# A change to a kernel

A Trainium2 kernel in raw Bass for eight cores. Each change is traced through the code before it is run; then its result is given, and at the end why.

## The inputs

From the reference program:

~~~python
kernel_name = 'mk_seq_postln_d1_jaxref_1024_2b0b7f'
~~~

The reference program's inputs, by name, type and shape, before any split over the cores:

~~~text
L0_attn_x: float32 [4, 4096, 1024]
L0_attn_W_in: float32 [1024, 3072]
L0_attn_b_in: float32 [3072]
L0_attn_k0: float32 [1, 1024, 128]
L0_attn_k1: float32 [1, 1024, 128]
L0_attn_gamma: float32 [1024]
L0_attn_beta: float32 [1024]
L0_attn_W_out: float32 [1024, 1024]
L0_attn_b_out: float32 [1024]
L0_ffn_norm1_w: float32 [1024]
L0_ffn_w1: float32 [4096, 1024]
L0_ffn_act_scale: float32 [1]
L0_ffn_act_bias: float32 [1]
L0_ffn_norm2_w: float32 [4096]
L0_ffn_w2: float32 [1024, 4096]
~~~

## The kernel

This version passes the check below. Parts that the changes do not touch are left out, as marked.

~~~python
import numpy as np
import ml_dtypes
import concourse.bass as bass
import concourse.mybir as mybir
from concourse.bass_utils import run_bass_kernel_spmd
F32 = mybir.dt.float32
BF16 = mybir.dt.bfloat16
F16 = mybir.dt.float16
F8 = mybir.dt.float8e4
OP = mybir.AluOpType
ACT = mybir.ActivationFunctionType
AX = mybir.AxisListType.X
BFnp = ml_dtypes.bfloat16
D = 1024
OPROJ = 3072
HID = 4096
KS = 128
TILE = 128
NHALO = 2
NT = 16
NALL = NHALO + NT
NWELEM = float(HID * D)
LEAD = 8
def _host_consts():
    t = np.arange(256)[:, None]
    f = np.arange(128)[None, :]
    turn = t * (f + 0.5)
    def wrap(p):
        p = np.mod(p, 256.0)
        p = np.where(p >= 128.0, p - 256.0, p)
        return np.where(p == -128.0, 0.0, p)
    cosp, sinp = wrap(turn + 64.0), wrap(turn + 128.0)
    blocks = [cosp[:128], sinp[:128], cosp[128:], sinp[128:],
              cosp[128:].T, sinp[128:].T, np.eye(128)]
    return {"phase": np.concatenate(blocks, axis=1).astype(BFnp)}
class Arena:
    def __init__(self, nc):
        self.nc = nc
        self.base = (nc.sbuf_base + 31) // 32 * 32
        self.total = nc.sbuf_top - self.base
        self.cur = 0
    def alloc(self, name, shape, dtype):
        per_part = int(np.prod(shape[1:])) * mybir.dt.size(dtype)
        off = (self.cur + 31) // 32 * 32
        self.cur = off + per_part
        assert self.cur <= self.total, \
            f"SBUF arena overflow at {name}: {self.cur} > {self.total}"
        return self.nc.alloc_sbuf_tensor_at(name, shape, dtype,
                                            offset=self.base + off)
def build_nc():
    nc = bass.Bass("TRN2", target_bir_lowering=False)
    def din(name, shape, dtype=F32):
        return nc.dram_tensor(name, shape, dtype, kind="ExternalInput").ap()
    x_own = din("x_own", [NT * TILE, D])
    x_halo = din("x_halo", [NHALO * TILE, D])
    hm = din("hm", [128, NHALO])
    W_in = din("W_in", [D, OPROJ])
    b_in = din("b_in", [1, OPROJ])
    kT_d = [din("k0_t", [KS, D]), din("k1_t", [KS, D])]
    gamma_t = din("gamma_t", [128, 8])
    beta_t = din("beta_t", [128, 8])
    W_out = din("W_out", [D, D])
    b_out = din("b_out", [1, D])
    nw1_r = din("nw1_r", [1, D])
    w1_t = din("w1_t", [D, HID])
    as_i = din("as_i", [1, 1])
    ab_i = din("ab_i", [1, 1])
    nw2_r = din("nw2_r", [1, HID])
    w2_t = din("w2_t", [HID, D])
    phase_d = din("c_phase", [128, 896], BF16)
    out_d = nc.dram_tensor("out", [NT * TILE, D], F32, kind="ExternalOutput").ap()
    sc_w2 = nc.dram_tensor("sc_w2", [128, 16 * D], F8, kind="Internal").ap()
    sc_nw2 = nc.dram_tensor("sc_nw2", [1, HID], BF16, kind="Internal").ap()
    sc_xp = nc.dram_tensor("sc_xp", [NT * TILE, D], BF16, kind="Internal").ap()
    ar = Arena(nc)
    A = ar.alloc
    ones_sq = A("ones_sq", [128, 128], F32)
    ones_row = A("ones_row", [1, 128], BF16)
    trig = A("trig", [128, 7 * 128], BF16)
    ident = A("ident", [128, 128], BF16)
    hm_s = A("hm_s", [128, NHALO], F32)
    gamma_s = A("gamma_s", [128, 8], F32)
    beta_s = A("beta_s", [128, 8], F32)
    cc = A("cc", [128, 4], F32)
    asab = A("asab", [128, 2], F32)
    wsum = [A(f"wsum{i}", [128, 32], F32) for i in range(2)]
    wq = [A(f"wq{i}", [128, 4], F32) for i in range(2)]
    ln = {p: A("ln" + p, [128, 5 * NALL], F32) for p in "12"}
    stat = A("stat", [128, 8 * NT], F32)
    ch = A("ch", [128, 8 * 2 * NT], F32)
    mv3 = A("mv3", [128, 8 * NT], F32)
    bnst = A("bnst", [128, 24], F32)
    ss2 = A("ss2", [128, 4 * NT], F32)
    am2 = A("am2", [128, 4 * NT], F32)
    ar.cur = (ar.cur + 31) // 32 * 32
    o_wq1 = ar.cur
    wq1 = A("wq1", [128, 8 * HID], F8)
    o_wg = ar.cur
    Wg = [A(f"Wg{g}", [128, 8 * D], BF16) for g in range(3)]
    o_wo = ar.cur
    Wo = A("Wo", [128, 8 * D], BF16)
    o_kt = ar.cur
    Ktab = [[A(f"K{k}{n}", [128, D], BF16) for n in "CI"] for k in range(2)]
    o_rows = ar.cur
    brow = [A(f"brow{g}", [128, D], BF16) for g in range(3)]
    bo = A("bo", [128, D], BF16)
    o_xr = ar.cur
    xr_own = [A(f"xr{i}", [128, D], F32) for i in range(6)]
    o_xn = ar.cur
    xn = [A(f"xn{i}", [128, D], BF16) for i in range(2)]
    v_own = [A(f"v{i}", [128, D], BF16) for i in range(3)]
    o_xnT = ar.cur
    xnT_own = [A(f"xnT{i}", [128, D], BF16) for i in range(4)]
    o_x1 = ar.cur
    x1_b = A("x1b", [128, D], BF16)
    y1 = [A(f"y1_{i}", [128, D], BF16) for i in range(3)]
    x2_b = A("x2b", [128, D], BF16)
    Pb = [A(f"Pb{i}", [128, D], BF16) for i in range(4)]
    y2 = A("y2", [128, D], BF16)
    y2T = A("y2T", [128, D], BF16)
    xpo = A("xpo", [128, D], BF16)
    lnj = A("lnj", [128, D], F8)
    kept_w = [A(f"kept{i}", [128, D], F8) for i in range(2)]
    o_stg = ar.cur
    stg = [A(f"stg{i}", [128, 1024], F32) for i in range(5)]
# ... lines 126 to 136 left out
    ar.cur = o_wg
    wq2a = A("wq2a", [128, 16 * D], F8)
    wq2b = A("wq2b", [128, 16 * D], F8)
    t2f = [A(f"t2f{i}", [128, D], F32) for i in range(4)]
    ar.cur = o_kt
# ... lines 142 to 146 left out
    xp_t = [None] + [A(f"xp{i}", [128, D], BF16) for i in (1, 2)]
    out_t = [A(f"outb{i}", [128, D], F32) for i in range(2)]
    t1 = A("t1", [128, D], F32)
    xq1 = A("xq1", [128, D], BF16)
    xp_t[0] = A("xp0", [128, D], BF16)
    xq1T = [A(f"xq1T{i}", [128, D], BF16) for i in range(2)]
    ar.cur = o_xn
    nw2r = A("nw2r", [128, HID], BF16)
    sqj = A("sqj", [128, D], BF16)
    ar.cur = o_xnT
    xq2T = [A(f"xq2T{i}", [128, D], BF16) for i in range(4)]
    ar.cur = o_x1
    q16 = [A(f"q16{i}", [128, D], F16) for i in range(2)]
    xq2o = [A(f"xq2o{i}", [128, D], BF16) for i in range(4)]
    def xr_b(j):
        return xr_head[j] if j < 3 else xr_own[(j - 3) % 6]
    def v_b(j):
        return v_head[j] if j < 5 else v_own[(j - 5) % 3]
    def xnT_b(j):
        return xnT_head[j] if j < 5 else xnT_own[(j - 5) % 4]
    from contextlib import ExitStack
    ctx = ExitStack()
    ps = [ctx.enter_context(nc.psum_tensor(f"ps{i}", [128, 1024], F32)) for i in range(4)]
    psT = [p.bitcast(BF16) for p in ps]
    def sem(name):
        return ctx.enter_context(nc.semaphore(name))
    def sems(name, n):
        return [sem(f"{name}{i}") for i in range(n)]
    from concourse.hw_specs import get_activation_tables
    sin_set = exp_set = None
    for _i, _funcs in enumerate(get_activation_tables(nc.m.arch).values()):
        fs = set(_funcs)
        if sin_set is None and ACT.Sin in fs:
            sin_set = _i
        if exp_set is None and {ACT.Identity, ACT.Square, ACT.Relu, ACT.Abs, ACT.Sign,
                                ACT.Ln, ACT.Exp}.issubset(fs):
            exp_set = _i
    MAGIC = 12582912.0
    eps5, eps8, nmagic = (cc[:, i:i + 1] for i in range(3))
    wf = {n: trig[:, i * 128:(i + 1) * 128]
          for i, n in enumerate(("f1a", "f2a", "f1b", "f2b", "i1", "i2", "ni1"))}
    def half(i, h):
        return ps[i][:, h * 512:(h + 1) * 512]
    xr_in = sems("xr_in", 9)
    phase_in, row_ld, small_in, kT_in = sem("phase_in"), sem("row_ld"), sem("small_in"), sems("kT_in", 2)
    win_in = sems("win_in", 3)
    wo_in = sem("wo_in")
    stg_in = sems("stg_in", 5)
    kept_out = sems("kept_out", 2)
    wq2b_in = sem("wq2b_in")
    ident_in, xpo_out = sem("ident_in"), sem("xpo_out")
    nw1_in, nw2_in, nw2_kept = sem("nw1_in"), sem("nw2_in"), sem("nw2_kept")
    xp_in = sems("xp_in", 3)
    out_done = sems("out_done", 2)
    row_mm, filt_mm, v_mm, x1_mm, x2_mm = (sem(n) for n in (
        "row_mm", "filt_mm", "v_mm", "x1_mm", "x2_mm"))
    f1_mm, i1_mm, f2_mm, i2_mm, o_mm, mean_mm, up_mm, down_mm = (sem(n) for n in (
        "f1_mm", "i1_mm", "f2_mm", "i2_mm", "o_mm", "mean_mm", "up_mm", "down_mm"))
    xn_turn, y2_turn, xq1_turn, xq2_turn = (sem(n) for n in (
        "xn_turn", "y2_turn", "xq1_turn", "xq2_turn"))
    cc_set, row_set, trig_set, k_set, v_raw, v_set = (sem(n) for n in (
        "cc_set", "row_set", "trig_set", "k_set", "v_raw", "v_set"))
    x1_set, x2_set, P1_set, P2_set, y1_set, y2_set, r_set = (sem(n) for n in (
        "x1_set", "x2_set", "P1_set", "P2_set", "y1_set", "y2_set", "r_set"))
    tot_set, scale_set, chain_set = (sem(n) for n in ("tot_set", "scale_set", "chain_set"))
    t1_set, am1_set, m1_set, q1_set, xq1_set = (sem(n) for n in (
        "t1_set", "am1_set", "m1_set", "q1_set", "xq1_set"))
    t2_set, am2_set, acc_set, m2_set, q2_set, xq2_set = (sem(n) for n in (
        "t2_set", "am2_set", "acc_set", "m2_set", "q2_set", "xq2_set"))
    add_set, bn_set, mv_set = (sem(n) for n in ("add_set", "bn_set", "mv_set"))
    xnh_set, xnTh_set = sem("xnh_set"), sem("xnTh_set")
    sin_done, st1_set, st2_set, job_done, w2a_done = (sem(n) for n in (
        "sin_done", "st1_set", "st2_set", "job_done", "w2a_done"))
    sq1_set, rs1_set, relu_set, relu2_set, sq2_set, rs2_set = (sem(n) for n in (
        "sq1_set", "rs1_set", "relu_set", "relu2_set", "sq2_set", "rs2_set"))
    xnT_set, y2T_set, xq1T_set, xq2T_set = (sem(n) for n in (
        "xnT_set", "y2T_set", "xq1T_set", "xq2T_set"))
    st3_set, on_set = sem("st3_set"), sem("on_set")
    ones_set, xn_set, xg_set, xadd_set, xpo_set, h_set = (sem(n) for n in (
        "ones_set", "xn_set", "xg_set", "xadd_set", "xpo_set", "h_set"))
    rounded, w2_rounded = (sem(n) for n in ("rounded", "w2_rounded"))
    NJ = 112
    def job(k):
        return ("sum", 0, k) if k < 32 else ("sum", 1, k - 32) if k < 64 else \
            ("round", 0, k - 64) if k < 96 else ("keep", 1, k - 80)
    def jobs_of(i):
        return (8 * (i - 3), 8 * (i - 2)) if i < 17 else (NJ, NJ)
    def kept(k):
        return kept_out[k % 2], 16 * ((k - 96) // 2 + 1)
    mean_step = {8: 0, 13: 1}
    def w_piece(w, n):
        if w == 0:
            c, dc = divmod(n, 8)
            return (w1_t[dc * 128:(dc + 1) * 128, c * 1024:(c + 1) * 1024],
                    wq1[:, dc * HID + c * 1024:dc * HID + (c + 1) * 1024])
        return (w2_t[n * 128:(n + 1) * 128, :],
                (wq2a, wq2b)[n // 16][:, (n % 16) * D:(n % 16 + 1) * D])
    def has_v(i):
        return LEAD - 1 <= i and i + 1 < NALL
    ring = [("filt", 0), ("filt", 1), ("t1", 0), ("filt", 2), ("filt", 3), ("t1", 1), ("row", 0),
            ("v", 0), ("t1", 2), ("v", 1), ("row", 1), ("t1", 3), ("v", 2), ("row", 2), ("t1", 4),
            ("v", 3), ("row", 3), ("t1", 5), ("v", 4), ("t1", 6), ("v", 5), ("t1", 7), ("v", 6),
            ("v", 7)]
    for i in range(1, NALL):
        ring += [("f1re", i), ("f1im", i), ("x1", i)]
        ring += [("t2", i - 2)] if i >= 4 else []
        ring += [("v", i + 1)] if has_v(i) else []
        ring += [("i1", i)]
        ring += [("f2re", i - 1), ("f2im", i - 1)] if i >= 3 else []
        ring += [("o", i - 2)] if i >= 4 else []
        ring += [("x2", i - 1)] if i >= 3 else []
        ring += [("mean", mean_step[i])] if i in mean_step else []
        ring += [("t1", i + 2)] if LEAD <= i + 2 < NALL else []
        ring += [("i2", i - 1)] if i >= 3 else []
    ring += [("f2re", 17), ("f2im", 17), ("t3", 0), ("x2", 17), ("t2", 16), ("up", 0), ("i2", 17),
             ("o", 16), ("up", 1), ("t2", 17), ("up", 2), ("t3", 1), ("up", 3), ("o", 17)]
    slot = {use: n % 4 for n, use in enumerate(ring)}
    ring_tail = {slot[use]: use for use in ring[-4:]}
    def read_out(kind, j):
        return {
            "row": (row_set, j + 1), "filt": (k_set, j + 1), "v": (v_raw, j + 1),
            "x1": (x1_set, j), "x2": (x2_set, j - 1),
            "f1re": (P1_set, 4 * j - 2), "f1im": (P1_set, 4 * j),
            "f2re": (P2_set, 4 * j - 6), "f2im": (P2_set, 4 * j - 4),
            "i1": (y1_set, j), "i2": (y2_set, j - 1), "o": (r_set, j - 1),
            "mean": (scale_set, 3 * j + 1), "up": (relu_set, j + 1),
            "t1": xnT_ready(j), "t2": (y2T_set, j - 1), "t3": (xq1T_set, j + 1),
        }[kind]
    def up_slot(t, c):
        return slot["up", c] if t == 0 else c % 2
    def down_slot(t):
        return 2 if t < NT - 1 else 0
    turns = []
    for _t in range(1, NT):
        turns += [(_t - 1, 0), (_t - 1, 1), (_t - 1, 2), (_t - 1, 3)]
        turns += [(_t + 1, None)] if _t + 1 < NT else []
    turns += [(NT - 1, c) for c in range(4)]
    def turn_half(t, c):
        return psT[3][:, D * (turns.index((t, c)) % 2):D * (turns.index((t, c)) % 2) + D]
    def xn_ready(j):
        return (xnh_set, j + 1) if j < LEAD else (xn_set, j - LEAD + 1)
    def xnT_ready(j):
        return (xnTh_set, j + 1) if j < LEAD else (xnT_set, j - LEAD + 1)
    def xr_landed(j):
        return (xr_in[6 + j], 16) if j < 3 else (xr_in[(j - 3) % 6], 16 * ((j - 3) // 6 + 1))
    def xp_landed(t):
        return xp_in[t % 3], 16 * (t // 3 + 1)
    def lncol(pre, j, k):
        return ln[pre][:, 5 * j + k:5 * j + k + 1]
    def col(buf, n, t, i):
        return buf[:, n * t + i:n * t + i + 1]
    def xsrc(j):
        return x_halo[j * TILE:(j + 1) * TILE, :] if j < NHALO else \
            x_own[(j - NHALO) * TILE:(j - NHALO + 1) * TILE, :]
    def tensor_program(e):
        def pair(kind, j):
            n = ring.index((kind, j))
            if n >= 4:
                e.wait_ge(*read_out(*ring[n - 4]))
            return slot[kind, j]
        def row(g):
            i = pair("row", g)
# ... lines 309 to 316 left out
        def filters(k):
            e.wait_ge(kT_in[k], 16)
            e.wait_ge(sin_done, 1)
            for n in range(2):
# ... lines 321 to 324 left out
                mm.then_inc(filt_mm, 1)
        def project(kind, j, g, done):
            i = pair(kind, j)
            for h in range(2):
                for c in range(8):
                    mm = e.matmul(half(i, h), xnT_b(j)[:, c * 128:(c + 1) * 128],
                                  Wg[g][:, c * D + h * 512:c * D + (h + 1) * 512],
                                  start=(c == 0), stop=(c == 7))
            mm.then_inc(done, 1)
        def turn(half_ps, src, done):
            for c in range(8):
                mm = e.transpose(half_ps[:, c * 128:(c + 1) * 128],
                                 src[:, c * 128:(c + 1) * 128], ident[:])
            mm.then_inc(done, 1)
        def turn_xn(j):
            i = pair("t1", j)
            if j == 0:
                e.wait_ge(ident_in, 16)
            e.wait_ge(*xn_ready(j))
            turn(psT[i][:, 0:D], xn[j % 2], xn_turn)
        def turn_y2(j):
            i = pair("t2", j)
            e.wait_ge(y2_set, j - 1)
            turn(psT[i][:, 0:D], y2, y2_turn)
        def turn_free(t, c):
            n = turns.index((t, c))
            if n < 2:
                e.wait_ge(*read_out(*ring_tail[3]))
            else:
                pt, pc = turns[n - 2]
                e.wait_ge(*((xq1T_set, pt + 1) if pc is None else (xq2T_set, 4 * pt + pc + 1)))
        def turn_xq1(t):
            if t < 2:
                half_ps = psT[pair("t3", t)][:, 0:D]
            else:
                half_ps = turn_half(t, None)
                turn_free(t, None)
            e.wait_ge(xq1_set, t + 1)
            turn(half_ps, xq1, xq1_turn)
        def turn_xq2(t, c):
            turn_free(t, c)
            e.wait_ge(xq2_set, 4 * t + c + 1)
            turn(turn_half(t, c), xq2o[c], xq2_turn)
        def proj_v(j):
            if j == 0:
                e.wait_ge(win_in[0], 128)
            e.wait_ge(xg_set, j + 1)
            project("v", j, 0, v_mm)
        def proj_x1(j):
            if j == 1:
                e.wait_ge(win_in[1], 128)
            project("x1", j, 1, x1_mm)
        def proj_x2(j):
            if j == NHALO:
                e.wait_ge(win_in[2], 128)
            project("x2", j, 2, x2_mm)
        def transform(re, im, j, prev, cur, done):
            for kind, a, b in ((re, "f1a", "f1b"), (im, "f2a", "f2b")):
                i = pair(kind, j)
                for h in range(2):
                    s = slice(h * 512, (h + 1) * 512)
                    e.matmul(half(i, h), wf[a], prev[:, s], start=True, stop=False)
                    mm = e.matmul(half(i, h), wf[b], cur[:, s], start=False, stop=True)
                mm.then_inc(done, 1)
        def forward1(j):
            if j == 1:
                e.wait_ge(trig_set, 3)
                e.wait_ge(v_set, 2)
            else:
                e.wait_ge(v_raw, j + 1)
            transform("f1re", "f1im", j, v_b(j - 1), v_b(j), f1_mm)
        def forward2(j):
            e.wait_ge(y1_set, j)
            transform("f2re", "f2im", j, y1[(j - 1) % 3], y1[j % 3], f2_mm)
        def inverse(kind, j, ready, n, done):
            i = pair(kind, j)
            for k, w in enumerate(("i1", "i2", "ni1", "i2")):
                e.wait_ge(ready, n + k + 1)
                for h in range(2):
                    s = slice(h * 512, (h + 1) * 512)
                    mm = e.matmul(half(i, h), wf[w], Pb[k][:, s], start=(k == 0),
                                  stop=(k == 3), skip_group_check=True)
            mm.then_inc(done, 1)
        def project_out(j):
            i = pair("o", j)
            if j == NHALO:
                e.wait_ge(wo_in, 128)
            e.wait_ge(y2T_set, j - 1)
            for h in range(2):
                for c in range(8):
                    mm = e.matmul(half(i, h), y2T[:, c * 128:(c + 1) * 128],
                                  Wo[:, c * D + h * 512:c * D + (h + 1) * 512],
                                  start=(c == 0), stop=(c == 7))
            mm.then_inc(o_mm, 1)
        def mean(w):
            i = pair("mean", w)
            e.wait_ge(tot_set, w + 1)
            e.matmul(ps[i][:, 0:1], ones_sq[:], wq[w][:, 0:1], start=True,
                     stop=True).then_inc(mean_mm, 1)
        def up(t, c):
            u = 4 * t + c
            if t == 0:
                i = pair("up", c)
            else:
                i = c % 2
                e.wait_ge(*(read_out(*ring_tail[i]) if u < 6 else (relu_set, u - 1)))
            if u == 0:
                e.wait_ge(job_done, NJ)
            if c == 0:
                e.wait_ge(xq1T_set, t + 1)
            for h in range(2):
                for dc in range(8):
                    o = dc * HID + c * 1024 + h * 512
                    mm = e.matmul(half(i, h), xq1T[t % 2][:, dc * 128:(dc + 1) * 128],
                                  wq1[:, o:o + 512], start=(dc == 0), stop=(dc == 7))
            mm.then_inc(up_mm, 1)
        def down(t, c):
            i = down_slot(t)
            if c == 0:
                if t == 0:
                    e.wait_ge(*read_out(*ring_tail[2]))
                elif t < NT - 1:
                    e.wait_ge(add_set, t)
                else:
                    e.wait_ge(relu_set, 4 * t + 3)
            if t == 0 and c < 2:
                e.wait_ge(w2a_done, 8 * (c + 1))
            elif t == 0 and c == 2:
                e.wait_ge(wq2b_in, 32)
            e.wait_ge(xq2T_set, 4 * t + c + 1)
            for h in range(2):
                for q in range(8):
                    n = c * 8 + q
                    o = (n % 16) * D + h * 512
                    mm = e.matmul(half(i, h), xq2T[c][:, q * 128:(q + 1) * 128],
                                  (wq2a, wq2b)[n // 16][:, o:o + 512],
                                  start=(c == 0 and q == 0), stop=(c == 3 and q == 7),
                                  skip_group_check=True)
            mm.then_inc(down_mm, 1)
        filters(0)
        turn_xn(0)
        filters(1)
        turn_xn(1)
        row(0)
        proj_v(0)
        turn_xn(2)
        proj_v(1)
        row(1)
        turn_xn(3)
        proj_v(2)
        row(2)
        turn_xn(4)
        proj_v(3)
        row(3)
        turn_xn(5)
        proj_v(4)
        turn_xn(6)
        proj_v(5)
        turn_xn(7)
        proj_v(6)
        proj_v(7)
        for i in range(1, NALL):
            forward1(i)
            proj_x1(i)
            if i >= 4:
                turn_y2(i - 2)
            if has_v(i):
                proj_v(i + 1)
            inverse("i1", i, P1_set, 4 * (i - 1), i1_mm)
            if i >= 3:
                forward2(i - 1)
            if i >= 4:
                project_out(i - 2)
            if i >= 3:
                proj_x2(i - 1)
            if i in mean_step:
                mean(mean_step[i])
            if LEAD <= i + 2 < NALL:
                turn_xn(i + 2)
            if i >= 3:
# ... lines 505 to 544 left out
    def vector_program(e):
        for i, val in enumerate((1e-5, 1e-8, -MAGIC)):
            e.memset(cc[:, i:i + 1], val).then_inc(cc_set, 1)
        def row(g):
            dst, scale = (brow[g], 1.0) if g < 3 else (bo, 0.5)
            e.tensor_scalar(dst[:], ps[slot["row", g]][:], scale, None, OP.mult)._wait_ge(
                row_mm, g + 1).then_inc(row_set, 1)
        def tables():
            e.tensor_scalar(trig[:, 0:512], sine[:, 0:512], 1.0, None, OP.mult)._wait_ge(
                sin_done, 1).then_inc(trig_set, 1)
            e.tensor_scalar(trig[:, 512:768], sine[:, 512:768], 1.0 / 128.0, None,
                            OP.mult).then_inc(trig_set, 1)
            e.tensor_scalar(trig[:, 768:896], sine[:, 512:640], -1.0 / 128.0, None,
                            OP.mult).then_inc(trig_set, 1)
        def filters(k):
            for n in range(2):
                e.tensor_scalar(Ktab[k][n][:], ps[slot["filt", 2 * k + n]][:], 1.0, None,
                                OP.mult)._wait_ge(filt_mm, 2 * k + n + 1).then_inc(k_set, 1)
        def normalise(j):
            if j >= 2:
                e.wait_ge(xn_turn, j - 1)
            e.tensor_scalar(xn[j % 2][:], xr_b(j)[:], lncol("1", j, 3), lncol("1", j, 4), OP.mult,
                            OP.add)._wait_ge(st1_set, 5 * (j + 1)).then_inc(xnh_set, 1)
        def take_xnT(j):
            if j == 0:
                e.wait_ge(small_in, 80)
            e.tensor_tensor(xnT_b(j)[:].rearrange("p (c r) -> p c r", c=8),
                            psT[slot["t1", j]][:, 0:D].rearrange("p (c r) -> p c r", c=8),
                            gamma_s[:].unsqueeze(2).to_broadcast([128, 8, 128]),
                            OP.mult)._wait_ge(xn_turn, j + 1).then_inc(xnTh_set, 1)
        def eval_v(j):
# ... lines 576 to 579 left out
            e.tensor_tensor(v_b(j)[:], ps[slot["v", j]][:], brow[0][:], OP.add)._wait_ge(
                v_mm, j + 1).then_inc(v_raw, 1)
            if j < NHALO:
                e.tensor_scalar(v_b(j)[:], v_b(j)[:], hm_s[:, j:j + 1], None, OP.mult)._wait_ge(
                    v_raw, j + 1).then_inc(v_set, 1)
        def eval_x1(j):
            if j >= 2:
                e.wait_ge(y1_set, j - 1)
            if j == 1:
                e.wait_ge(row_set, 4)
            e.tensor_tensor(x1_b[:], ps[slot["x1", j]][:], brow[1][:], OP.add)._wait_ge(
                x1_mm, j).then_inc(x1_set, 1)
        def eval_x2(j):
            if j >= 3:
                e.wait_ge(y2_set, j - 2)
            e.tensor_tensor(x2_b[:], ps[slot["x2", j]][:], brow[2][:], OP.add)._wait_ge(
                x2_mm, j - 1).then_inc(x2_set, 1)
        def take_y2T(j):
            if j > NHALO:
                e.wait_ge(o_mm, j - 2)
            e.tensor_scalar(y2T[:], psT[slot["t2", j]][:, 0:D], 1.0, None, OP.mult)._wait_ge(
                y2_turn, j - 1).then_inc(y2T_set, 1)
        def products(k, j):
            n, mm, done = ((j, f1_mm, P1_set), (j - 1, f2_mm, P2_set))[k]
            for m, (part, tab) in enumerate(((0, 0), (0, 1), (1, 1), (1, 0))):
                i = slot["f%d%s" % (k + 1, ("re", "im")[part]), j]
                e.tensor_tensor(Pb[m][:], ps[i][:], Ktab[k][tab][:], OP.mult)._wait_ge(
                    mm, 2 * n - 1 + part).then_inc(done, 1)
        def products1(j):
            if j == 1:
                e.wait_ge(k_set, 4)
            elif j < 4:
                e.wait_ge(i1_mm, j - 1)
            else:
                e.wait_ge(i2_mm, j - 3)
            products(0, j)
        def products2(j):
            if j < 17:
                e.wait_ge(i1_mm, j + 1)
            else:
                e.wait_ge(i2_mm, 15)
            products(1, j)
        def gate1(j):
            if j >= 4:
                e.wait_ge(f2_mm, 2 * (j - 3))
            e.wait_ge(x1_set, j)
            e.tensor_tensor(y1[j % 3][:], ps[slot["i1", j]][:], x1_b[:], OP.mult)._wait_ge(
                i1_mm, j).then_inc(y1_set, 1)
        def gate2(j):
            if j > NHALO:
                e.wait_ge(y2_turn, j - 2)
            e.wait_ge(x2_set, j - 1)
            e.tensor_tensor(y2[:], ps[slot["i2", j]][:], x2_b[:], OP.mult)._wait_ge(
                i2_mm, j - 1).then_inc(y2_set, 1)
        def residual(j):
            b = xr_b(j)
            e.wait_ge(xadd_set, j - 1)
            e.scalar_tensor_tensor(b[:], b[:], 2.0, ps[slot["o", j]][:], OP.mult,
                                   OP.add)._wait_ge(o_mm, j - 1).then_inc(r_set, 1)
        def mean_a(w):
            e.reduce_sum(wq[w][:, 0:1], wsum[w][:], axis=AX)._wait_ge(
                job_done, 32 * (w + 1)).then_inc(tot_set, 1)
        def mean_b(w):
            i = slot["mean", w]
            e.tensor_scalar(wq[w][:, 2:3], ps[i][:, 0:1], 1.0 / NWELEM, 1e-5, OP.mult,
                            OP.max)._wait_ge(mean_mm, w + 1).then_inc(scale_set, 1)
            e.reciprocal(wq[w][:, 1:2], wq[w][:, 2:3])._wait_ge(
                scale_set, 3 * w + 1).then_inc(scale_set, 1)
            e.tensor_scalar(wq[w][:, 3:4], wq[w][:, 2:3], -1.0, None,
                            OP.mult).then_inc(scale_set, 1)
        n16 = [0]
        chain_n = [0]
        def round_to(dst, src, m_col, ready, k, qs, ds):
            q = q16[n16[0] % 2]
            n16[0] += 1
            e.tensor_scalar(q[:], src, m_col, 1536.0, OP.mult, OP.add)._wait_ge(
                ready, k).then_inc(qs[0], 1)
            e.tensor_scalar(dst[:], q[:], -1536.0, None, OP.add)._wait_ge(*qs).then_inc(ds, 1)
# ... lines 658 to 667 left out
        def quant1(t):
            am = col(stat, 8, t, 1)
            if t == 0:
                e.wait_ge(nw1_in, 16)
                e.wait_ge(xpo_set, 12)
            e.tensor_tensor(t1[:], xp_t[t % 3][:], nw1r[:], OP.mult)._wait_ge(
                *xp_landed(t)).then_inc(t1_set, 1)
            e.reduce_max(am, t1[:], axis=AX, apply_absolute_value=True)._wait_ge(
                t1_set, t + 1).then_inc(am1_set, 1)
            e.wait_ge(am1_set, t + 1)
            scale_chain(t, 0, am, 0, rs1_set, m1_set)
            if t >= 1:
                e.wait_ge(xq1_turn, t)
            round_to(xq1, t1[:], col(ch, 8, 2 * t, 4), chain_set, chain_n[0],
                     (q1_set, t + 1), xq1_set)
        def eval_up(t, c):
            u = 4 * t + c
            if u == 0:
                e.wait_ge(nw2_in, 16)
            e.tensor_tensor(t2f[c][:], t2f[c][:], nw2r[:, c * 1024:(c + 1) * 1024],
                            OP.mult)._wait_ge(sq2_set, u + 1).then_inc(t2_set, 1)
            e.reduce_max(col(am2, 4, t, c), t2f[c][:], axis=AX, apply_absolute_value=True)._wait_ge(
                t2_set, u + 1).then_inc(am2_set, 1)
        def quant2(t):
            ss, am = col(stat, 8, t, 2), col(stat, 8, t, 3)
            e.reduce_sum(ss, ss2[:, 4 * t:4 * t + 4], axis=AX)._wait_ge(
                sq2_set, 4 * t + 4).then_inc(acc_set, 1)
            e.reduce_max(am, am2[:, 4 * t:4 * t + 4], axis=AX)._wait_ge(
                am2_set, 4 * t + 4).then_inc(acc_set, 1)
            e.wait_ge(acc_set, 2 * t + 2)
            scale_chain(t, 1, am, 1, rs2_set, m2_set)
        m_ready = [0]
        def round2(t, c):
            u = 4 * t + c
            if c == 0:
                m_ready[0] = chain_n[0]
            if t >= 1:
                e.wait_ge(xq2_turn, u - 3)
            round_to(xq2o[c], t2f[c][:], col(ch, 8, 2 * t + 1, 4), chain_set, m_ready[0],
                     (q2_set, u + 1), xq2_set)
# ... lines 708 to 755 left out
        eval_v(7)
        for i in range(1, NALL):
            products1(i)
            eval_x1(i)
# ... lines 760 to 808 left out
    def scalar_program(e):
        def table(sid):
            e.add_instruction(mybir.InstLoadActFuncSet(
                name=nc.get_next_instruction_name(), act_func_set_id=sid, ins=[], outs=[]))
# ... lines 813 to 823 left out
        def ln1(j):
            e.wait_ge(*xr_landed(j))
            ln_stats("1", j, j, xr_b(j), st1_set)
        def ln2(j):
            e.wait_ge(r_set, j - 1)
            ln_stats("2", j, j - 2, xr_b(j), st2_set)
        def take_xnT(j):
            if j >= 9:
                e.wait_ge(x2_mm, j - 5)
            e.activation(xnT_b(j)[:], psT[slot["t1", j]][:, 0:D], ACT.Identity)._wait_ge(
                xn_turn, j + 1).then_inc(xnT_set, 1)
        def take_xq1T(t):
            if t == 0:
                e.wait_ge(xpo_set, 13)
            if t >= 2:
                e.wait_ge(up_mm, 4 * (t - 1))
            src = psT[slot["t3", t]][:, 0:D] if t < 2 else turn_half(t, None)
            e.activation(xq1T[t % 2][:], src, ACT.Identity)._wait_ge(
                xq1_turn, t + 1).then_inc(xq1T_set, 1)
        def take_xq2T(t, c):
            if t >= 1:
                e.wait_ge(down_mm, 4 * (t - 1) + c + 1)
            e.activation(xq2T[c][:], turn_half(t, c), ACT.Identity)._wait_ge(
                xq2_turn, 4 * t + c + 1).then_inc(xq2T_set, 1)
        def work(first, end):
            for k in range(first, end):
                kind, w, n = job(k)
                b = stg[k % 5]
                if kind == "sum":
                    e.activation(b[:], b[:], ACT.Abs, accum_out=wsum[w][:, n:n + 1])._wait_ge(
                        stg_in[k % 5], 16 * (k // 5 + 1)).then_inc(job_done, 1)
                else:
                    if kind == "round" and n == 0:
                        e.wait_ge(x2_mm, 4)
                        e.wait_ge(xpo_set, 1)
                    if k >= 98:
                        e.wait_ge(*kept(k - 2))
                    dst = w_piece(w, n)[1] if kind == "round" else kept_w[k % 2][:]
                    e.activation(dst, b[:], ACT.Sign, bias=nmagic,
                                 saturate=False)._wait_ge(rounded, k - 63).then_inc(job_done, 1)
        def w2_sign(n):
            if n == 0:
                e.wait_ge(v_mm, NALL)
            e.activation(w_piece(1, n)[1], stg[(NJ + n) % 5][:], ACT.Sign, bias=nmagic,
                         saturate=False)._wait_ge(w2_rounded, n + 1).then_inc(w2a_done, 1)
        def quant1(t):
            lnv, rs = (col(ch, 8, 2 * t, i) for i in (0, 1))
            if t == 0:
                e.wait_ge(x1_set, 17)
            else:
                e.wait_ge(sq1_set, t)
            e.activation(xpsq[:], xp_t[t % 3][:], ACT.Square, accum_out=col(stat, 8, t, 0))._wait_ge(
                *xp_landed(t)).then_inc(sq1_set, 1)
            e.activation(lnv, col(stat, 8, t, 0), ACT.Ln, scale=1.0 / D, bias=eps8)._wait_ge(
                sq1_set, t + 1).then_inc(rs1_set, 1)
            e.activation(rs, lnv, ACT.Exp, scale=-0.5)._wait_ge(
                rs1_set, 2 * t + 1).then_inc(rs1_set, 1)
        def relu(t, c):
            u = 4 * t + c
            if c == 0:
                e.wait_ge(m1_set, t + 1)
            if u == 0:
                e.wait_ge(P1_set, 68)
            if u == 1:
                e.wait_ge(P2_set, 64)
            if u >= 2:
                e.wait_ge(h_set, u - 1)
            e.activation(r1s[c % 2][:], ps[up_slot(t, c)][:], ACT.Relu,
                         scale=col(ch, 8, 2 * t, 5))._wait_ge(up_mm, u + 1).then_inc(relu_set, 1)
        def square(t, c):
            u = 4 * t + c
            r = r1s[c % 2]
            e.activation(r[:], r[:], ACT.Square)._wait_ge(relu_set, u + 1).then_inc(relu2_set, 1)
        def power(t, c):
            u = 4 * t + c
            e.wait_ge(*((sq2_set, u) if u else (f1_mm, 34)))
            e.activation(sqj[:], t2f[c][:], ACT.Square, accum_out=col(ss2, 4, t, c))._wait_ge(
                h_set, u + 1).then_inc(sq2_set, 1)
        def quant2(t):
            lnv, rs = (col(ch, 8, 2 * t + 1, i) for i in (0, 1))
            e.activation(lnv, col(stat, 8, t, 2), ACT.Ln, scale=1.0 / HID, bias=eps8)._wait_ge(
                acc_set, 2 * t + 1).then_inc(rs2_set, 1)
            e.activation(rs, lnv, ACT.Exp, scale=-0.5)._wait_ge(
                rs2_set, 2 * t + 1).then_inc(rs2_set, 1)
        def norm(t):
            var, nmu, lnv, rs, nmr = (col(mv3, 8, t, i) for i in range(1, 6))
            o = out_t[t % 2]
            e.activation(lnv, var, ACT.Ln, bias=eps5)._wait_ge(mv_set, 2 * t + 1).then_inc(
                st3_set, 1)
            e.activation(rs, lnv, ACT.Exp, scale=-0.5)._wait_ge(st3_set, 3 * t + 1).then_inc(
                st3_set, 1)
            e.wait_ge(mv_set, 2 * t + 2)
            e.activation(nmr, nmu, ACT.Identity, scale=rs)._wait_ge(st3_set, 3 * t + 2).then_inc(
                st3_set, 1)
            e.activation(o[:], o[:], ACT.Identity, bias=nmr, scale=rs)._wait_ge(
                st3_set, 3 * t + 3).then_inc(on_set, 1)
        e.dma_start(out=ident[:], in_=phase_d[:, 768:896]).then_inc(ident_in, 16)
        e.dma_start(out=gamma_s[:], in_=gamma_t).then_inc(small_in, 16)
        e.dma_start(out=beta_s[:], in_=beta_t).then_inc(small_in, 16)
        e.dma_start(out=hm_s[:], in_=hm).then_inc(small_in, 16)
        e.dma_start(out=asab[:, 0:1], in_=as_i[0, :].partition_broadcast(128)).then_inc(small_in, 16)
        e.dma_start(out=asab[:, 1:2], in_=ab_i[0, :].partition_broadcast(128)).then_inc(small_in, 16)
        table(sin_set)
        e.activation(sine[:], phase[:], ACT.Sin, scale=float(np.float32(2.0 * np.pi / 256.0)))._wait_ge(
            phase_in, 16).then_inc(sin_done, 1)
        table(exp_set)
        e.wait_ge(cc_set, 3)
        for j in range(LEAD):
            ln1(j)
        for i in range(3, NALL):
            first, end = jobs_of(i)
            if i >= 5:
                ln2(i - 3)
            if i == 17:
                quant1(0)
                for n in range(3):
                    w2_sign(n)
            mid = (first + end) // 2
            work(first, mid)
            if LEAD <= i + 2 < NALL:
                ln1(i + 2)
            work(mid, end)
            if LEAD <= i + 2 < NALL:
                take_xnT(i + 2)
        take_xq1T(0)
        ln2(15)
        for n in range(3, 6):
            w2_sign(n)
        ln2(16)
        quant1(1)
        w2_sign(6)
        w2_sign(7)
        relu(0, 0)
        square(0, 0)
        w2_sign(8)
        power(0, 0)
        relu(0, 1)
        square(0, 1)
        w2_sign(9)
        w2_sign(10)
        power(0, 1)
        take_xq1T(1)
        relu(0, 2)
        square(0, 2)
        w2_sign(11)
        w2_sign(12)
        power(0, 2)
        ln2(17)
        relu(0, 3)
        square(0, 3)
        w2_sign(13)
        power(0, 3)
        w2_sign(14)
        w2_sign(15)
        for t in range(1, NT):
            quant2(t - 1)
            relu(t, 0)
            square(t, 0)
            relu(t, 1)
            power(t, 0)
            square(t, 1)
            take_xq2T(t - 1, 0)
            take_xq2T(t - 1, 1)
            power(t, 1)
            relu(t, 2)
            square(t, 2)
            if t >= 2:
                norm(t - 2)
            power(t, 2)
            take_xq2T(t - 1, 2)
            if t + 1 < NT:
                quant1(t + 1)
            relu(t, 3)
            square(t, 3)
            take_xq2T(t - 1, 3)
            if t + 1 < NT:
                take_xq1T(t + 1)
            power(t, 3)
        quant2(NT - 1)
        take_xq2T(NT - 1, 0)
        take_xq2T(NT - 1, 1)
        norm(NT - 2)
        take_xq2T(NT - 1, 2)
        take_xq2T(NT - 1, 3)
        norm(NT - 1)
    def gpsimd_program(e):
        for g in range(3):
            for c in range(8):
                e.dma_start(out=Wg[g][:, c * D:(c + 1) * D],
                            in_=W_in[c * 128:(c + 1) * 128, g * D:(g + 1) * D]).then_inc(
                    win_in[g], 16)
            if g == 0:
                e.dma_start(out=row_in[:], in_=b_in).then_inc(row_ld, 16)
                e.dma_start(out=orow_in[:], in_=b_out).then_inc(row_ld, 16)
                e.memset(ones_row[:], 1.0).then_inc(ones_set, 1)
                e.memset(ones_sq[:], 1.0).then_inc(ones_set, 1)
        def normalise1(j):
            e.wait_ge(xn_turn, j - 1)
            e.tensor_scalar(xn[j % 2][:], xr_b(j)[:], lncol("1", j, 3), lncol("1", j, 4), OP.mult,
                            OP.add)._wait_ge(st1_set, 5 * (j + 1)).then_inc(xn_set, 1)
        def normalise2(j):
            if j > NHALO:
                e.wait_ge(xpo_out, 16 * (j - 2))
            e.tensor_scalar(xpo[:], xr_b(j)[:], lncol("2", j, 3), lncol("2", j, 4), OP.mult,
                            OP.add)._wait_ge(st2_set, 5 * (j - 1)).then_inc(xpo_set, 1)
        def beta_head(j):
            if j == 0:
                e.wait_ge(small_in, 80)
            s = xnT_b(j)[:].rearrange("p (c r) -> p c r", c=8)
            e.tensor_tensor(s, s, beta_s[:].unsqueeze(2).to_broadcast([128, 8, 128]),
                            OP.add)._wait_ge(*xnT_ready(j)).then_inc(xg_set, 1)
        def gamma_beta(j):
            e.wait_ge(*xnT_ready(j))
            for c in range(8):
                s = xnT_b(j)[:, c * 128:(c + 1) * 128]
                op = e.tensor_scalar(s, s, gamma_s[:, c:c + 1], beta_s[:, c:c + 1], OP.mult, OP.add)
            op.then_inc(xg_set, 1)
        def xadd(j):
            if j == NHALO:
                e.wait_ge(row_set, 4)
            b = xr_b(j)
            e.tensor_tensor(b[:], b[:], bo[:], OP.add)._wait_ge(*xn_ready(j)).then_inc(xadd_set, 1)
        def work(first, end):
            for k in range(first, end):
                kind, w, n = job(k)
                b = stg[k % 5]
                if kind != "sum":
                    if n in (0, 16):
                        e.wait_ge(scale_set, 3 * w + 3)
                    e.tensor_scalar(b[:], b[:], wq[w][:, 1:2], MAGIC, OP.mult, OP.add)._wait_ge(
                        stg_in[k % 5], 16 * (k // 5 + 1)).then_inc(rounded, 1)
        def affine(t, c):
            u = 4 * t + c
            if t >= 1:
                e.wait_ge(q2_set, u - 3)
            else:
                e.wait_ge(x2_mm, 16)
            e.tensor_scalar(t2f[c][:], r1s[c % 2][:], asab[:, 0:1], asab[:, 1:2], OP.mult,
                            OP.add)._wait_ge(relu2_set, u + 1).then_inc(h_set, 1)
        def w2_round(n):
            k = NJ + n
            b = stg[k % 5]
            if n == 0:
                e.wait_ge(scale_set, 6)
            e.wait_ge(stg_in[k % 5], 16 * (k // 5 + 1))
            e.tensor_scalar(b[:], b[:], wq[1][:, 1:2], MAGIC, OP.mult, OP.add).then_inc(
                w2_rounded, 1)
        e.dma_start(out=sc_nw2, in_=nw2_r).then_inc(nw2_kept, 16)
        for j in range(LEAD):
            beta_head(j)
        e.wait_ge(filt_mm, 4)
        for c in range(8):
            e.dma_start(out=Wo[:, c * D:(c + 1) * D],
                        in_=W_out[c * 128:(c + 1) * 128, :]).then_inc(wo_in, 16)
        for j in range(NHALO, 6):
            xadd(j)
        for i in range(3, NALL):
            first, end = jobs_of(i)
            mid = (first + end) // 2
            if i == 17:
                e.wait_ge(v_raw, NALL)
                e.dma_start(out=nw1r[:], in_=nw1_r[0, :].partition_broadcast(128)).then_inc(nw1_in, 16)
                for n in range(5):
                    w2_round(n)
            work(first, mid)
            if LEAD <= i + 1 < NALL:
                gamma_beta(i + 1)
            if i >= 5:
                normalise2(i - 3)
            work(mid, end)
            if i + 3 >= 6 and i + 3 <= LEAD - 1:
                xadd(i + 3)
            if LEAD <= i + 2 < NALL:
                normalise1(i + 2)
                xadd(i + 2)
        w2_round(5)
        normalise2(15)
        w2_round(6)
        w2_round(7)
        normalise2(16)
        w2_round(8)
        affine(0, 0)
        w2_round(9)
        w2_round(10)
        affine(0, 1)
        w2_round(11)
        w2_round(12)
        affine(0, 2)
        normalise2(17)
        w2_round(13)
        affine(0, 3)
        w2_round(14)
        w2_round(15)
        for t in range(1, NT):
            for c in range(4):
                affine(t, c)
    def sync_program(e):
        def xload(j):
            if j >= 9:
                e.wait_ge(xpo_set, j - 7)
            e.dma_start(out=xr_b(j)[:], in_=xsrc(j)).then_inc(xr_landed(j)[0], 16)
        def xp_store(j):
            e.wait_ge(xpo_set, j - 1)
            e.dma_start(out=sc_xp[(j - NHALO) * TILE:(j - NHALO + 1) * TILE, :],
                        in_=xpo[:]).then_inc(xpo_out, 16)
        def kT_load(k):
            e.dma_start(out=kT[k][:], in_=kT_d[k]).then_inc(kT_in[k], 16)
        def xp_load(t):
            if t == 0:
                e.wait_ge(xpo_set, 12)
            elif t < 3:
                e.wait_ge(xpo_set, 14)
            else:
                e.wait_ge(add_set, t - 2)
            e.wait_ge(xpo_out, 16 * min(t + 1, NT))
            e.dma_start(out=xp_t[t % 3][:],
                        in_=sc_xp[t * TILE:(t + 1) * TILE, :]).then_inc(xp_in[t % 3], 16)
        def load(k):
            w, n = job(k)[1:] if k < NJ else (1, k - NJ)
            e.dma_start(out=stg[k % 5][:], in_=w_piece(w, n)[0]).then_inc(stg_in[k % 5], 16)
        def work(first, end):
            for k in range(first, end):
                e.wait_ge(job_done, k + 1)
                if k >= 96:
                    e.dma_start(out=sc_w2[:, (k - 96) * D:(k - 95) * D],
                                in_=kept_w[k % 2][:]).then_inc(kept_out[k % 2], 16)
                load(k + 5)
        def wq2b_load(h):
            if h == 0:
                e.wait_ge(x1_mm, NALL - 1)
                e.wait_ge(*kept(NJ - 2))
                e.wait_ge(*kept(NJ - 1))
            e.dma_start(out=wq2b[:, 8 * h * D:8 * (h + 1) * D],
                        in_=sc_w2[:, 8 * h * D:8 * (h + 1) * D]).then_inc(wq2b_in, 16)
        def w2_next(first, end):
            for n in range(first, end):
                e.wait_ge(w2a_done, n + 1)
                load(NJ + n + 5)
        def store(t):
            e.wait_ge(on_set, t + 1)
            e.dma_start(out=out_d[t * TILE:(t + 1) * TILE, :], in_=out_t[t % 2][:]).then_inc(
                out_done[t % 2], 16)
        e.dma_start(out=phase[:], in_=phase_d[:, 0:768]).then_inc(phase_in, 16)
        xload(0)
        kT_load(0)
        kT_load(1)
        xload(1)
        xload(2)
        e.wait_ge(win_in[0], 128)
        for j in range(3, 9):
            xload(j)
        e.wait_ge(row_mm, 4)
        e.wait_ge(filt_mm, 4)
        for k in range(5):
            load(k)
        for i in range(3, NALL):
            first, end = jobs_of(i)
            mid = (first + end) // 2
            work(first, mid)
            if 9 <= i + 3 < NALL:
                xload(i + 3)
            if i >= 5:
                xp_store(i - 3)
            if i == 16:
                xp_load(0)
            work(mid, end)
        e.wait_ge(f1_mm, 34)
        e.wait_ge(nw2_kept, 16)
        e.dma_start(out=nw2r[:], in_=sc_nw2[0, :].partition_broadcast(128)).then_inc(nw2_in, 16)
        w2_next(0, 3)
        xp_load(1)
        w2_next(3, 6)
        xp_store(15)
        w2_next(6, 9)
        xp_store(16)
        w2_next(9, 11)
        wq2b_load(0)
        wq2b_load(1)
        xp_store(17)
        for t in range(1, NT):
            if t + 1 < NT:
                xp_load(t + 1)
            if t >= 2:
                store(t - 2)
        store(NT - 2)
        store(NT - 1)
        e.wait_ge(out_done[0], 16 * NT // 2)
        e.wait_ge(out_done[1], 16 * NT // 2)
    with nc.Block() as block:
        @block.sync
        def _(e):
            sync_program(e)
        @block.tensor
        def _(e):
            tensor_program(e)
        @block.vector
        def _(e):
            vector_program(e)
        @block.scalar
        def _(e):
            scalar_program(e)
        @block.gpsimd
        def _(e):
            gpsimd_program(e)
    ctx.close()
    return nc
def kernel(L0_attn_x, L0_attn_W_in, L0_attn_b_in, L0_attn_k0, L0_attn_k1,
           L0_attn_gamma, L0_attn_beta, L0_attn_W_out, L0_attn_b_out,
           L0_ffn_norm1_w, L0_ffn_w1, L0_ffn_act_scale, L0_ffn_act_bias,
           L0_ffn_norm2_w, L0_ffn_w2):
    x = np.ascontiguousarray(np.asarray(L0_attn_x, dtype=np.float32))
    B, T, _ = x.shape
    consts = _host_consts()
    nc = build_nc()
    shared = {
        "W_in": np.ascontiguousarray(np.asarray(L0_attn_W_in, np.float32)),
        "b_in": np.ascontiguousarray(np.asarray(L0_attn_b_in, np.float32)).reshape(1, OPROJ),
        "k0_t": np.ascontiguousarray(np.asarray(L0_attn_k0, np.float32).reshape(D, KS).T),
        "k1_t": np.ascontiguousarray(np.asarray(L0_attn_k1, np.float32).reshape(D, KS).T),
        "gamma_t": np.ascontiguousarray(
            np.asarray(L0_attn_gamma, np.float32).reshape(8, 128).T),
        "beta_t": np.ascontiguousarray(
            np.asarray(L0_attn_beta, np.float32).reshape(8, 128).T),
        "W_out": np.ascontiguousarray(np.asarray(L0_attn_W_out, np.float32)),
        "b_out": np.ascontiguousarray(np.asarray(L0_attn_b_out, np.float32)).reshape(1, D),
        "nw1_r": np.ascontiguousarray(np.asarray(L0_ffn_norm1_w, np.float32)).reshape(1, D),
        "w1_t": np.ascontiguousarray(np.asarray(L0_ffn_w1, np.float32).T),
# ... lines 1251 to 1274 left out
    for core in range(8):
        b, h = core // 2, core % 2
        s = h * (NT * TILE)
        out[b, s:s + NT * TILE] = res.results[core]["out"]
    return out
~~~

## The check

Each version is built for the chip and then run in the instruction-level simulator with its race detector on. The run must end, and the outputs must be finite and agree with the reference within bounds. A version can fail by a data race, a semaphore race, a deadlock, NaN or inf, wrong values, a read of memory that it has not written, or a refusal by the build. The simulator fills memory that was never written with NaN and refuses most reads of bytes that still belong to an earlier tile.

## Change 1, to the kernel above

~~~diff
--- before.py
+++ after.py
@@ -69,7 +69,7 @@
     w2_t = din("w2_t", [HID, D])
     phase_d = din("c_phase", [128, 896], BF16)
     out_d = nc.dram_tensor("out", [NT * TILE, D], F32, kind="ExternalOutput").ap()
-    sc_w2 = nc.dram_tensor("sc_w2", [128, 16 * D], F8, kind="Internal").ap()
+    sc_w2 = nc.dram_tensor("sc_w2", [128, 24 * D], F8, kind="Internal").ap()
     sc_nw2 = nc.dram_tensor("sc_nw2", [1, HID], BF16, kind="Internal").ap()
     sc_xp = nc.dram_tensor("sc_xp", [NT * TILE, D], BF16, kind="Internal").ap()
     ar = Arena(nc)
@@ -193,7 +193,7 @@
     wo_in = sem("wo_in")
     stg_in = sems("stg_in", 5)
     kept_out = sems("kept_out", 2)
-    wq2b_in = sem("wq2b_in")
+    kept_in = sems("kept_in", 3)
     ident_in, xpo_out = sem("ident_in"), sem("xpo_out")
     nw1_in, nw2_in, nw2_kept = sem("nw1_in"), sem("nw2_in"), sem("nw2_kept")
     xp_in = sems("xp_in", 3)
@@ -225,12 +225,12 @@
     ones_set, xn_set, xg_set, xadd_set, xpo_set, h_set = (sem(n) for n in (
         "ones_set", "xn_set", "xg_set", "xadd_set", "xpo_set", "h_set"))
     rounded, w2_rounded = (sem(n) for n in ("rounded", "w2_rounded"))
-    NJ = 112
+    NJ = 120
     def job(k):
         return ("sum", 0, k) if k < 32 else ("sum", 1, k - 32) if k < 64 else \
-            ("round", 0, k - 64) if k < 96 else ("keep", 1, k - 80)
+            ("round", 0, k - 64) if k < 96 else ("keep", 1, k - 88)
     def jobs_of(i):
-        return (8 * (i - 3), 8 * (i - 2)) if i < 17 else (NJ, NJ)
+        return tuple(NJ * (m - 3) // 14 for m in (i, i + 1)) if i < 17 else (NJ, NJ)
     def kept(k):
         return kept_out[k % 2], 16 * ((k - 96) // 2 + 1)
     mean_step = {8: 0, 13: 1}
@@ -447,10 +447,10 @@
                     e.wait_ge(add_set, t)
                 else:
                     e.wait_ge(relu_set, 4 * t + 3)
-            if t == 0 and c < 2:
-                e.wait_ge(w2a_done, 8 * (c + 1))
-            elif t == 0 and c == 2:
-                e.wait_ge(wq2b_in, 32)
+            if t == 0 and c == 0:
+                e.wait_ge(w2a_done, 8)
+            elif t == 0:
+                e.wait_ge(kept_in[c - 1], 16)
             e.wait_ge(xq2T_set, 4 * t + c + 1)
             for h in range(2):
                 for q in range(8):
@@ -947,34 +947,26 @@
                 take_xnT(i + 2)
         take_xq1T(0)
         ln2(15)
-        for n in range(3, 6):
+        for n in range(3, 5):
             w2_sign(n)
         ln2(16)
         quant1(1)
-        w2_sign(6)
-        w2_sign(7)
+        for n in range(5, 8):
+            w2_sign(n)
         relu(0, 0)
         square(0, 0)
-        w2_sign(8)
         power(0, 0)
         relu(0, 1)
         square(0, 1)
-        w2_sign(9)
-        w2_sign(10)
         power(0, 1)
         take_xq1T(1)
         relu(0, 2)
         square(0, 2)
-        w2_sign(11)
-        w2_sign(12)
         power(0, 2)
         ln2(17)
         relu(0, 3)
         square(0, 3)
-        w2_sign(13)
         power(0, 3)
-        w2_sign(14)
-        w2_sign(15)
         for t in range(1, NT):
             quant2(t - 1)
             relu(t, 0)
@@ -1048,7 +1040,7 @@
                 kind, w, n = job(k)
                 b = stg[k % 5]
                 if kind != "sum":
-                    if n in (0, 16):
+                    if n in (0, 8):
                         e.wait_ge(scale_set, 3 * w + 3)
                     e.tensor_scalar(b[:], b[:], wq[w][:, 1:2], MAGIC, OP.mult, OP.add)._wait_ge(
                         stg_in[k % 5], 16 * (k // 5 + 1)).then_inc(rounded, 1)
@@ -1101,19 +1093,11 @@
         w2_round(6)
         w2_round(7)
         normalise2(16)
-        w2_round(8)
         affine(0, 0)
-        w2_round(9)
-        w2_round(10)
         affine(0, 1)
-        w2_round(11)
-        w2_round(12)
         affine(0, 2)
         normalise2(17)
-        w2_round(13)
         affine(0, 3)
-        w2_round(14)
-        w2_round(15)
         for t in range(1, NT):
             for c in range(4):
                 affine(t, c)
@@ -1148,13 +1132,15 @@
                     e.dma_start(out=sc_w2[:, (k - 96) * D:(k - 95) * D],
                                 in_=kept_w[k % 2][:]).then_inc(kept_out[k % 2], 16)
                 load(k + 5)
-        def wq2b_load(h):
-            if h == 0:
-                e.wait_ge(x1_mm, NALL - 1)
+        def kept_load(q):
+            if q == 0:
+                e.wait_ge(v_mm, NALL)
                 e.wait_ge(*kept(NJ - 2))
                 e.wait_ge(*kept(NJ - 1))
-            e.dma_start(out=wq2b[:, 8 * h * D:8 * (h + 1) * D],
-                        in_=sc_w2[:, 8 * h * D:8 * (h + 1) * D]).then_inc(wq2b_in, 16)
+            if q == 1:
+                e.wait_ge(x1_mm, NALL - 1)
+            place = (wq2a[:, 8 * D:16 * D], wq2b[:, 0:8 * D], wq2b[:, 8 * D:16 * D])[q]
+            e.dma_start(out=place, in_=sc_w2[:, 8 * q * D:8 * (q + 1) * D]).then_inc(kept_in[q], 16)
         def w2_next(first, end):
             for n in range(first, end):
                 e.wait_ge(w2a_done, n + 1)
@@ -1192,13 +1178,11 @@
         e.dma_start(out=nw2r[:], in_=sc_nw2[0, :].partition_broadcast(128)).then_inc(nw2_in, 16)
         w2_next(0, 3)
         xp_load(1)
-        w2_next(3, 6)
+        kept_load(0)
+        kept_load(1)
+        kept_load(2)
         xp_store(15)
-        w2_next(6, 9)
         xp_store(16)
-        w2_next(9, 11)
-        wq2b_load(0)
-        wq2b_load(1)
         xp_store(17)
         for t in range(1, NT):
             if t + 1 < NT:
~~~

### Trace

1. Hunks in order.
- `sc_w2` grows from 16*D to 24*D columns of F8 in DRAM.
- `wq2b_in` becomes `kept_in`, three semaphores.
- `NJ` is 120; keep jobs take piece `k - 88`; `jobs_of` divides 120 jobs over i = 3..16.
- `down(0, c)`: c = 0 waits `w2a_done` 8, the others `kept_in[c - 1]` 16.
- Scalar: `w2_sign(8..15)` removed, 3..7 regrouped.
- GpSimd: the keep scale wait moves to n = 8; `w2_round(8..15)` removed.
- Sync: `kept_load(q)` replaces `wq2b_load`; `w2_next(3, 11)` removed; kept loads precede `xp_store(15)`.

2. Job indices. k = 96 gives piece 8 and k = 119 gives piece 31: 24 pieces. The store `sc_w2[:, (k - 96) * D:(k - 95) * D]` ends at column 24*D for k = 119, inside the tensor. Pieces 0..7 go through `w2_round`/`w2_sign`, so all 32 are covered once.

3. Job ranges. `NJ * (m - 3) // 14` gives starts 0, 8, 17, 25, 34, 42, 51, 60, 68, 77, 85, 94, 102, 111 for i = 3..16, and 120 at the end. All three queues call the same function and compute the same `mid`, so no job is lost or repeated. `up(0, 0)` waits `job_done` NJ = 120, and exactly 120 increments come.

4. Staging slots. `work` on sync ends with `load(k + 5)` at k = 119, which is load 124, piece `124 - NJ` = 4. `w2_next(0, 3)` issues loads 125..127, pieces 5..7. Is a buffer overwritten early? Load `NJ+n+5` reuses the slot of `NJ+n` after `w2a_done` n+1, when its sign has finished. `w2_round(5)` has k = 125, slot 0, wait 16*26; slot 0 receives loads 0, 5, ..., 125, which is 26. The counts agree.

5. Are the means early enough? Job 31 lies in i = 6 (25..33), as before. Job 63 lies in the first half of i = 10 (60..63). So `job_done` 32 and 64, for `mean_a`, arrive no later than before.

6. Can the earlier scale waits close a cycle? Job 64 now runs in the second half of i = 10 on GpSimd and needs `scale_set` 3, from the mean at tensor step 8. That step's `proj_v(9)` needs `gamma_beta(9)`, issued at GpSimd i = 8. No cycle.
Job 96 is tighter: at i = 14 the range is 94..101, mid 98, so it runs in the first half, ahead of `gamma_beta(15)`, and needs `scale_set` 6. Tensor step 13 reaches `mean(1)` after `proj_v(14)`, which needs `xg_set` 15 from `gamma_beta(14)` at GpSimd i = 13, itself needing `take_xnT(14)` at scalar i = 12. `turn_xn(15)` comes after the mean. `x1` at step 13 follows `("t1", 14)` by four ring places and needs that same `xnT`. All lie before i = 14 on scalar and GpSimd.

7. The vector place of `mean_b(1)` is left out. The ring bounds it: `mean, t1, i2, f1re(14), f1im(14)` puts `f1im(14)` four places after the mean, so it waits `scale_set` 4; `products1(14)` on vector needs `f1im`, so a passing order has `mean_b(1)` before it. Does vector up to there need i = 14 work? `residual(11)` needs `xadd(11)`, issued at GpSimd i = 9. Nothing printed reaches forward, so the suspicion falls.

8. The sync half-steps: at i = 14, `xload(17)` waits `xpo_set` 10, from `normalise2(11)` at GpSimd i = 14 after jobs 94..97. Those need loads up to 97, issued by sync once job 92 is done, in i = 13. They progress.

9. Kept buffers. Job 98 waits `kept(96)` = 16 on `kept_out[0]`; each buffer's next sign waits for its last store. `kept(118)` is 16*12 and `kept(119)` is 16*12; each semaphore gets 12 stores. `kept_load(0)` waits both, so the DRAM reads follow the landing of all 24 stores. The Trainium skill's DMA page says a later DMA on the same queue is not ordered by that queue and needs the full completion count; these waits supply it.

10. Destination bytes. Each `Wg[g]` is 8*1024*2 = 16384 bytes; `wq2a` and `wq2b` are 16384 each, thus exactly Wg[0] and Wg[1]. `kept_load(0)` writes the upper half of Wg[0], last read by `proj_v(17)`: `e.wait_ge(v_mm, NALL)` closes it. `kept_load(1)` and (2) write Wg[1], read by x1 projections: `x1_mm` 17 closes both. `w2_sign(0..7)` writes wq2a columns 0..8D, disjoint from `kept_load(0)`.

11. Readers. `down(0, 1)` reads pieces 8..15 in wq2a's upper half: `kept_in[0]` and columns 0..8D of `sc_w2`, pieces 8..15. c = 2 gets pieces 16..23, c = 3 gets 24..31, each with its own semaphore at the full 16. No shared-count ambiguity is left.

12. Tail order. Scalar: signs 0..2, `take_xq1T(0)`, `ln2(15)`, 3, 4, `ln2(16)`, `quant1(1)`, 5..7. Rounds 0..4 are at GpSimd i = 17; round 5 precedes `normalise2(15)`, rounds 6 and 7 follow it. `quant1(1)` needs `xp_load(1)`, which needs `xpo_set` 14 from `normalise2(15)`, which needs `ln2(15)`, earlier on scalar. `w2_next(0, 3)` needs only signs 0..2. `kept_load` needs `v_mm`, `x1_mm` 17 and stores. `normalise2(16)` needs `xp_store(15)`, now after the kept loads, and nothing in those loads waits on it. No cycle.

13. Which orders left with the removed blocks? Formerly `down(0, 1)` needed `w2a_done` 16, whose last rounds followed `normalise2(17)`. `out_t` lies after o_kt, over `xr_own` slots by the visible sizes, though lines 142 to 146 are left out. Could the write of `out_t` now overtake `normalise2(16)` or (17)? The output of t = 0 needs `down(0, 3)`, hence `xq2T_set` 4, hence `quant2(0)` with `sq2_set` 4, hence `h_set` 4 from `affine(0, 3)`, which follows `normalise2(17)` on GpSimd. The Pool cores may drift apart, but each serves its own partitions in order and completion needs all eight, so `h_set` 4 implies those reads are done. `ln2(17)` precedes `power(0, 3)` on scalar likewise. The order survives through the data.

14. The GpSimd test `n in (0, 8)` also fires on round piece 8 with `scale_set` 3, already met. Keep piece 8 waits 6. Semaphores grow by two. Tensor lines 505 to 544 and vector lines 708 to 755 and 760 to 808 are left out and are not judged.

15. Weighing: no fault was found. The riskiest new access is `kept_load(0)` writing over Wg[0] while other projections still run; `e.wait_ge(v_mm, NALL)` closes it, and the two `kept` waits close its DRAM side. The forecast is that the version passes.

Verdict before the run: it passes the check (chance of passing: 90 in 100).

### Result

The version passed the check. It also gave the right result on a Trainium2 chip.

## Why change 1 passed

A near version read memory that it had not written, or went out of bounds:

~~~text
RuntimeError: Attempt to read data for sbuf tensor wq1_55 (id: 18) accessed memory that's uninitialized
~~~

From that version to this one:

~~~diff
--- before.py
+++ after.py
@@ -1041,5 +1041,5 @@
                 b = stg[k % 5]
                 if kind != "sum":
-                    if n in (0, 16):
+                    if n in (0, 8):
                         e.wait_ge(scale_set, 3 * w + 3)
                     e.tensor_scalar(b[:], b[:], wq[w][:, 1:2], MAGIC, OP.mult, OP.add)._wait_ge(
~~~

The easiest place to break was the first keep job. `("keep", 1, k - 88)` makes job 96 piece 8, where the base's `k - 80` made it piece 16. GpSimd takes the scale guard by piece number, so the guard had to follow: `if n in (0, 8):` then `e.wait_ge(scale_set, 3 * w + 3)`. For w = 1 that is `scale_set` 6, reached only after `mean_b(1)` has written `wq[1][:, 1:2]` with `reciprocal`.

The near version kept `(0, 16)`. Job 96 then met no scale wait; its `tensor_scalar` waited only for `stg_in`, and jobs 96 to 103 stood ahead of the first keep guard, at piece 16, job 104. The message reports an uninitialized read of `wq1_55`. Two tensors are allocated as "wq1", the `wq[1]` scalars and the F8 weights; the scalars are the one meant, since the only differing line guards their read, while the printed reads of the F8 weights, in `up`, follow `e.wait_ge(job_done, NJ)` in both versions.

In the base, `(0, 16)` protected the read because its first keep piece was 16. The new schedule also brings job 96 into i = 14, first half (94 to 97), instead of i = 15. The rule is from the code and the message: a reader on another engine needs a wait from which it follows that the producer has finished. This version passed on the chip too; no chip run of the near version is given.

The trace in hindsight. Step 14 decided it: "Keep piece 8 waits 6", after step 2 had put job 96 at piece 8. It gave this one line and did not say that the old test would miss pieces 8 to 15; step 15 ranked `kept_load(0)` as riskiest instead, though the near run shows the scale guard was the place that broke. Step 6 showed that the wait closes no cycle. Step 7 reasoned around the unseen place of `mean_b(1)`, and step 13 placed `out_t` over `xr_own` "by the visible sizes", which the printed sizes alone do not give: they put `out_t` at 4096 to 12288 bytes past `o_kt`, and `xr_own` starts at 16384, so that placing rests on the lines left out. The result leaves no fault in either for this version.

To carry over. When a change renumbers the pieces that a job list hands out, check each wait that is taken only at fixed piece numbers: it must still fire on the first job that reads the guarded value.
